# A change to a kernel

A Trainium2 kernel in Tile for eight cores. Each change is traced through the code before it is run; then its result is given, and at the end why.

## The inputs

From the reference program:

~~~python
kernel_name = 'mk_cond_seq_d2_seqx_r8_b96f96'
~~~

The reference program's inputs, by name, type and shape, before any split over the cores:

~~~text
x: bfloat16 [2, 512, 144]
cond_1152: bfloat16 [2, 144]
L0_cond_ln1_w: bfloat16 [144]
L0_cond_ln1_b: bfloat16 [144]
L0_cond_wq: bfloat16 [144, 144]
L0_cond_wk: bfloat16 [144, 144]
L0_cond_wv: bfloat16 [144, 144]
L0_cond_wo: bfloat16 [144, 144]
L0_cond_wo_b: bfloat16 [144]
L0_cond_ln2_w: bfloat16 [144]
L0_cond_ln2_b: bfloat16 [144]
L0_cond_fc1_w: bfloat16 [144, 576]
L0_cond_fc1_b: bfloat16 [576]
L0_cond_fc2_w: bfloat16 [576, 144]
L0_cond_fc2_b: bfloat16 [144]
L0_cond_ada_w: bfloat16 [144, 864]
L0_cond_ada_b: bfloat16 [864]
L1_cond_w_adaln: bfloat16 [144, 864]
L1_cond_b_adaln: bfloat16 [864]
L1_cond_w_qkv: bfloat16 [144, 432]
L1_cond_b_qkv: bfloat16 [432]
L1_cond_w_proj: bfloat16 [144, 144]
L1_cond_b_proj: bfloat16 [144]
L1_cond_w_gate: bfloat16 [144, 4]
L1_cond_w1: bfloat16 [4, 144, 576]
L1_cond_b1: bfloat16 [4, 576]
L1_cond_w2: bfloat16 [4, 576, 144]
L1_cond_b2: bfloat16 [4, 144]
~~~

## The kernel

This version passes the check below.

~~~python
from concourse import mybir, bass
BF = mybir.dt.bfloat16
FP = mybir.dt.float16
F32 = mybir.dt.float32
I32 = mybir.dt.int32
ACT = mybir.ActivationFunctionType
OP = mybir.AluOpType
AX = mybir.AxisListType
ENG = mybir.EngineType
D = 144
H = 16
HD = 9
HID = 576
C2 = 72
NE = 4
LNEXP = "natural_log_exp_and_others"
PAIRS = [(g, hf) for g in range(4) for hf in range(2)]
NSUB = 32
SHIFT = 60.0
RS_LIMIT = 1.0e30
WARM = (7, 0, 2, 1, 1, 1, 2)
def input_shard_spec():
    return {
        "x": ("core_a", None, None),
        "cond_1152": ("core_a", None),
    }
def kernel(tc, ins, outs):
    with (
        tc.tile_pool(name="cst", bufs=1) as cst,
        tc.tile_pool(name="wrk", bufs=2) as wrk,
        tc.tile_pool(name="pbuf", bufs=4) as pbuf,
        tc.tile_pool(name="pss", bufs=2, space=bass.MemoryType.PSUM) as pss,
        tc.tile_pool(name="pst", bufs=2, space=bass.MemoryType.PSUM) as pst,
        tc.tile_pool(name="psq", bufs=1, space=bass.MemoryType.PSUM) as psq,
        tc.tile_pool(name="psa", bufs=1, space=bass.MemoryType.PSUM) as psa,
    ):
        q_v = tc.nc.vector.snap(tc.nc.vector.partition_id() % 4)
        q_p = tc.nc.tensor.snap((tc.nc.tensor.partition_id() % 4) * 128)
        pa_ = tc.nc.scalar.partition_id()
        slots = [tc.nc.scalar.snap((pa_ // 4) * 4 + (pa_ + 1 + i) % 4) for i in range(3)]
        with tc.manual_schedule(engines={ENG.PE, ENG.DVE, ENG.Activation, ENG.Pool, ENG.SP}):
            body(tc, ins, outs, cst, wrk, pbuf, pss, pst, psq, psa, q_v, q_p, slots)
def body(tc, ins, outs, cst, wrk, pbuf, pss, pst, psq, psa, q_v, q_p, slots):
    nc = tc.nc
    out = outs[0]
    V, S, G, PE, SP = nc.vector, nc.scalar, nc.gpsimd, nc.tensor, nc.sync
    def T(shape, dt=FP, name=None):
        return cst.tile(shape, dt, name=name)
    def s_tile():
        return pss.tile([128, 1024], F32, name="s", tag="s")
    def st_tile(dt=F32):
        if dt == F32:
            return pst.tile([128, 512], F32, name="st", tag="st")
        return pst.tile([128, 1024], FP, name="sth", tag="st")
    def pq_tile():
        return psq.tile([128, 512], F32, name="pq", tag="pq")
    def acc_tile():
        return psa.tile([128, 512], F32, name="acc", tag="acc")
    row = lambda ap: ap.rearrange("(o n) -> o n", o=1)
    colv = lambda ap: ap.rearrange("(c p) -> p c", p=C2)
    k72 = lambda ap: ap.rearrange("(c p) n -> p c n", p=C2)
    def kr(c):
        return C2 + 1 if c == 0 else C2
    xall = T([128, 4, D], BF, name="xall")
    cT = T([C2, 2], BF, name="cT")
    ada0 = T([C2 + 1, 2, 6 * D], BF, name="ada0")
    ada1 = T([C2 + 1, 2, 6 * D], BF, name="ada1")
    wq0 = T([C2, 2, D], BF, name="wq0")
    wk0 = T([C2, 2, D], BF, name="wk0")
    wv0 = T([128, 2, D], BF, name="wv0")
    lnp = T([C2, 4, 2], BF, name="lnp")
    wo0 = T([C2 + 1, 2, D], BF, name="wo0")
    f1 = T([128, 2, HID], BF, name="f1")
    f2 = T([128, 5, D], BF, name="f2")
    wqkv = T([128, 2, 3 * D], BF, name="wqkv")
    wo1 = T([C2 + 1, 2, D], BF, name="wo1")
    wg = T([C2, 2, NE], BF, name="wg")
    w1 = T([128, 2, NE, HID], BF, name="w1")
    w2 = T([128, NE, 5, D], BF, name="w2")
    ident = T([128, 128], name="ident")
    G.memset(ident[:], 0.0)
    G.affine_select(
        out=ident[:], in_=ident[:], compare_op=OP.not_equal, fill=1.0, base=0, pattern=[[-1, 128]],
        channel_multiplier=1,
    )
    G.memset(f1[64:128].rearrange("p c n -> p (c n)").bitcast(F32), 0.0)
    G.memset(wqkv[64:128].rearrange("p c n -> p (c n)").bitcast(F32), 0.0)
    V.memset(wv0[64:128].rearrange("p c n -> p (c n)").bitcast(F32), 0.0)
    adw0 = k72(ins["L0_cond_ada_w"][:, :])
    SP.dma_start(out=xall[:], in_=ins["x"][0].rearrange("(p q) d -> p q d", q=4))
    S.dma_start(out=cT[:], in_=colv(ins["cond_1152"][0]))
    SP.dma_start(out=ada0[0:C2, :, 0 : 2 * D], in_=adw0[:, :, 0 : 2 * D])
    S.preload_act_table_set(LNEXP)
    SP.dma_start(out=lnp[:, 0, :], in_=colv(ins["L0_cond_ln1_w"][:]))
    SP.dma_start(out=ada0[C2 : C2 + 1, 0, :], in_=row(ins["L0_cond_ada_b"][:]))
    SP.dma_start(out=lnp[:, 1, :], in_=colv(ins["L0_cond_ln1_b"][:]))
    SP.dma_start(out=wk0[:], in_=k72(ins["L0_cond_wk"][:, :]))
    SP.dma_start(out=wq0[:], in_=k72(ins["L0_cond_wq"][:, :]))
    SP.dma_start(out=wv0[0:C2], in_=k72(ins["L0_cond_wv"][:, :]))
    SP.dma_start(out=ada0[0:C2, :, 2 * D :], in_=adw0[:, :, 2 * D :])
    SP.dma_start(out=lnp[:, 2, :], in_=colv(ins["L0_cond_ln2_w"][:]))
    SP.dma_start(out=lnp[:, 3, :], in_=colv(ins["L0_cond_ln2_b"][:]))
    SP.dma_start(out=wo0[0:C2], in_=k72(ins["L0_cond_wo"][:, :]))
    SP.dma_start(out=wo0[C2 : C2 + 1, 0, :], in_=row(ins["L0_cond_wo_b"][:]))
    SP.dma_start(out=f1[0:C2], in_=k72(ins["L0_cond_fc1_w"][:, :]))
    SP.dma_start(out=f1[C2 : C2 + 1, 0, :], in_=row(ins["L0_cond_fc1_b"][:]))
    SP.dma_start(out=f2[:, 0:4, :], in_=ins["L0_cond_fc2_w"][0:512, :].rearrange("(k p) n -> p k n", p=128))
    SP.dma_start(out=f2[0:64, 4, :], in_=ins["L0_cond_fc2_w"][512:576, :])
    SP.dma_start(out=f2[64:65, 4, :], in_=row(ins["L0_cond_fc2_b"][:]))
    SP.dma_start(out=ada1[0:C2], in_=k72(ins["L1_cond_w_adaln"][:, :]))
    SP.dma_start(out=ada1[C2 : C2 + 1, 0, :], in_=row(ins["L1_cond_b_adaln"][:]))
    SP.dma_start(out=wqkv[0:C2], in_=k72(ins["L1_cond_w_qkv"][:, :]))
    SP.dma_start(out=wqkv[C2 : C2 + 1, 0, :], in_=row(ins["L1_cond_b_qkv"][:]))
    SP.dma_start(out=wo1[0:C2], in_=k72(ins["L1_cond_w_proj"][:, :]))
    SP.dma_start(out=wo1[C2 : C2 + 1, 0, :], in_=row(ins["L1_cond_b_proj"][:]))
    SP.dma_start(out=wg[:], in_=k72(ins["L1_cond_w_gate"][:, :]))
    for e in range(NE):
        SP.dma_start(
            out=w2[:, e, 0:4, :], in_=ins["L1_cond_w2"][e, 0:512, :].rearrange("(k p) n -> p k n", p=128)
        )
    SP.dma_start(out=w2[0:64, :, 4, :], in_=ins["L1_cond_w2"][:, 512:576, :].rearrange("e p n -> p e n"))
    SP.dma_start(out=w2[64:65, :, 4, :], in_=ins["L1_cond_b2"][:, :].rearrange("(o e) n -> o e n", o=1))
    zt = T([128, 512], name="zt")
    V.memset(zt[:].bitcast(F32), 0.0)
    ident_one = T([128, 1], name="ident_one")
    V.memset(ident_one[:], 1.0)
    sc = T([C2 + 1, 2], name="sc")
    V.memset(sc[64 : C2 + 1, :], 1.0)
    hmask = T([128, 4, NSUB], name="hmask")
    G.memset(hmask[:], 1.0 / 3.0)
    G.affine_select(
        out=hmask[:], in_=hmask[:], compare_op=OP.is_ge, fill=0.0, base=0, pattern=[[-32, 4], [0, NSUB]],
        channel_multiplier=1,
    )
    G.affine_select(
        out=hmask[:], in_=hmask[:], compare_op=OP.is_ge, fill=0.0, base=HD - 1, pattern=[[32, 4], [0, NSUB]],
        channel_multiplier=-1,
    )
    bmask = T([128, 4], name="bmask")
    G.memset(bmask[:], 1.0)
    G.affine_select(
        out=bmask[:], in_=bmask[:], compare_op=OP.is_ge, fill=0.0, base=0, pattern=[[-32, 4]], channel_multiplier=1
    )
    G.affine_select(
        out=bmask[:], in_=bmask[:], compare_op=OP.is_ge, fill=0.0, base=31, pattern=[[32, 4]], channel_multiplier=-1
    )
    wkp = [T([128, 2, H, 32], BF, name="wkp%d" % l) for l in range(2)]
    wqp = [T([128, 2, H, 32], BF, name="wqp%d" % l) for l in range(2)]
    sB = T([C2 + 1, 2, 128], name="sB")
    eps = T([128, 2], F32, name="eps")
    V.memset(eps[:, 0:1], 1e-5)
    V.memset(eps[:, 1:2], 1e-6)
    z32 = lambda t: t[:].rearrange("p c h d -> p (c h d)").bitcast(F32)
    V.memset(z32(wkp[0]), 0.0)
    V.memset(wkp[0][64 : C2 + 1, 0, :, HD], 3.0)
    V.memset(wkp[0][64 : C2 + 1, 0, :, HD + 1], -3.0 * SHIFT)
    V.memset(wkp[0][64:C2, 0, :, HD : HD + 2], 0.0)
    G.memset(z32(wqp[0]), 0.0)
    G.memset(wqp[0][64 : C2 + 1, 0, :, HD + 1], 1.0)
    G.memset(wqp[0][64:C2, 0, :, HD + 1], 0.0)
    hT0 = T([128, 2, 512], name="hT0")
    def hpad(eng, t, c1=True):
        f32 = lambda ap: ap.bitcast(F32)
        eng.memset(f32(t[64:128, :, :].rearrange("p c n -> p (c n)")), 0.0)
        if c1:
            eng.memset(t[64 : C2 + 1, 0, :], 1.0)
    hpad(V, hT0)
    Ms = [T([128, 4, 4, 32], name="M%d" % l) for l in range(2)]
    for m_ in Ms:
        G.memset(m_[:].rearrange("p a b c -> p (a b c)").bitcast(F32), 0.0)
    xh = T([128, 4, D], name="xh")
    xown = T([128, 1, D], F32, name="xown")
    sl8 = T([C2, 8, 2], F32, name="sl8")
    V.memset(sl8[:], 0.0)
    V.tensor_copy(sl8[:, 6:7, 0:1], sl8[:, bass.ds(q_v, 1), 1:2])
    for i in range(3):
        S.copy(sl8[:, 7:8, 0:1], sl8[:, bass.ds(slots[i], 1), 1:2])
    mv = T([128, 4, 2], F32, name="mv0")
    rs0 = T([128, 4], F32, name="rs0")
    sts6 = T([128, 4, 6], F32, name="sts6")
    cc_ = T([C2, 2], F32, name="cc_")
    se = T([C2, 2], F32, name="se")
    V.tensor_scalar(out=cc_[:], in0=cT[:], scalar1=-80.0, scalar2=None, op0=OP.max)
    S.activation(se[:], cc_[:], ACT.Exp, scale=-1.0)
    V.bn_stats(sts6[:, 0, :], xall[:, 0, :])
    V.bn_stats(sts6[:, 1, :], xall[:, 1, :])
    V.tensor_scalar(out=se[:], in0=se[:], scalar1=1.0, scalar2=None, op0=OP.add)
    V.bn_stats(sts6[:, 2, :], xall[:, 2, :])
    V.reciprocal(se[:], se[:])
    V.bn_stats(sts6[:, 3, :], xall[:, 3, :])
    V.tensor_tensor(out=sc[0:C2, :], in0=se[:], in1=cT[:], op=OP.mult)
    for j in range(4):
        V.bn_aggr(mv[:, j, :], sts6[:, j, :])
    def rstd(dst, var, n, e):
        t = wrk.tile([128, 4], F32, name="lnv")
        S.activation(t[:, 0:n], var, ACT.Ln, bias=eps[:, e : e + 1])
        S.activation(dst, t[:, 0:n], ACT.Exp, scale=-0.5)
    rstd(rs0[:], mv[:, :, 1], 4, 0)
    def mod_cols(ada, idx, p, o):
        for i in idx:
            for cc in range(2):
                for kc in range(2):
                    k = kr(kc)
                    PE.matmul(
                        p[0:C2, o : o + 1], ada[0:k, kc, i * D + cc * C2 : i * D + (cc + 1) * C2], sc[0:k, kc : kc + 1],
                        start=(kc == 0), stop=(kc == 1),
                    )
                o += 1
    A0 = T([C2, 2, 2], F32, name="A0")
    B0 = T([C2, 2, 2], F32, name="B0")
    def affine0(l, p):
        V.scalar_tensor_tensor(out=A0[:, l, :], in0=p[0:C2, 2:4], scalar=1.0, in1=lnp[:, 2 * l, :], op0=OP.add, op1=OP.mult)
        V.scalar_tensor_tensor(out=B0[:, l, :], in0=p[0:C2, 2:4], scalar=1.0, in1=lnp[:, 2 * l + 1, :], op0=OP.add, op1=OP.mult)
        V.tensor_tensor(out=B0[:, l, :], in0=p[0:C2, 0:2], in1=B0[:, l, :], op=OP.add)
    acc = acc_tile()
    def warm(n, cols=512):
        for _ in range(n):
            PE.matmul(
                acc[:, 512 - cols : 512], zt[:, 0:128], zt[:, 0:cols], start=False, stop=True, skip_group_check=True
            )
    def acc_zero():
        PE.matmul(acc[:, :], zt[:, 0:128], zt[:, :], start=True, stop=True, skip_group_check=True)
    acc_zero()
    PE.matmul(
        acc[:, 384:512], zt[:, 0:128], zt[:, bass.ds(q_p, 128)], start=False, stop=True, skip_group_check=True
    )
    warm(WARM[0])
    pm = s_tile()
    mod_cols(ada0, (0, 1), pm, 0)
    wpad = lambda w: w.rearrange("p c (h d) -> p c h d", d=HD)
    G.tensor_copy(wkp[0][0:C2, :, :, 0:HD], wpad(wk0[:]))
    def norm0(eng, j):
        eng.tensor_scalar(
            out=xh[:, j, :], in0=xall[:, j, :], scalar1=mv[:, j, 0:1], scalar2=rs0[:, j : j + 1],
            op0=OP.subtract, op1=OP.mult,
        )
    pts = [st_tile(FP), st_tile(FP)]
    nmr = T([128, 1], F32, name="nmr")
    V.scalar_tensor_tensor(
        out=nmr[:], in0=mv[:, 3, 0:1], scalar=-1.0, in1=rs0[:, 3:4], op0=OP.mult, op1=OP.mult
    )
    for j in range(3):
        norm0(V, j)
    S.activation(xh[:, 3, :], xall[:, 3, :], ACT.Identity, scale=rs0[:, 3:4], bias=nmr[:])
    G.tensor_copy(wqp[0][0:C2, :, :, 0:HD], wpad(wq0[:]))
    affine0(0, pm)
    warm(2)
    for j in range(4):
        for c in range(2):
            PE.transpose(pts[c][0:C2, j * 128 : (j + 1) * 128], xh[:, j, c * C2 : (c + 1) * C2], ident[:])
    V.tensor_scalar(
        out=hT0[0:C2, 0, :], in0=pts[0][0:C2, 0:512], scalar1=A0[:, 0, 0:1], scalar2=B0[:, 0, 0:1], op0=OP.mult, op1=OP.add
    )
    V.tensor_copy(xown[:], xall[:, bass.ds(q_v, 1), :])
    S.activation(hT0[0:C2, 1, :], pts[1][0:C2, 0:512], ACT.Identity, bias=B0[:, 0, 1:2], scale=A0[:, 0, 1:2])
    vh = T([128, 4, H, 10], name="vh")
    oT = T([C2 + 1, 2, 128], name="oT")
    h2 = T([128, 2, 128], name="h2")
    hm = T([128, 5, 128], name="hm")
    hO1 = T([128, 2, 128], name="hO1")
    lg = T([128, 8], F32, name="lg")
    hme = T([128, NE, 5, 128], name="hme")
    kT = T([128, 4, 512], name="kT")
    qT = T([128, 4, 128], name="qT")
    g_sb = [T([128, 2, D], F32, name="g%d" % l) for l in range(2)]
    wo_f = [T([C2 + 1, 2, D], name="wof%d" % l) for l in range(2)]
    f2_f = T([128, 5, D], name="f2f")
    w2_f = T([128, NE, 5, D], name="w2f")
    G.tensor_copy(sB[0 : C2 + 1, :, :], sc[:, :].unsqueeze(2).to_broadcast([C2 + 1, 2, 128]))
    G.memset(vh[:, :, :, HD], 1.0)
    G.memset(oT[64 : C2 + 1, 0, :], 1.0)
    h4 = T([128, 2, 128], name="h4")
    hT1 = T([128, 2, 3, 128], name="hT1")
    G.memset(w1[64:128, 0].rearrange("p e n -> p (e n)").bitcast(F32), 0.0)
    G.memset(w1[64:128, 1].rearrange("p e n -> p (e n)").bitcast(F32), 0.0)
    for c in range(2):
        SP.dma_start(
            out=w1[0:C2, c, :, :], in_=ins["L1_cond_w1"][:, c * C2 : (c + 1) * C2, :].rearrange("e p h -> p e h")
        )
    SP.dma_start(out=w1[C2 : C2 + 1, 0, :, :], in_=ins["L1_cond_b1"][:, :].rearrange("(o e) h -> o e h", o=1))
    hpad(G, h2)
    hpad(G, hO1)
    hpad(G, h4)
    G.memset(hT1[64:128].rearrange("p c i n -> p (c i n)").bitcast(F32), 0.0)
    G.memset(hm[64:65, 4, :], 1.0)
    G.memset(lg[:], -3.0e38)
    G.memset(hme[64:65, :, 4, :], 1.0)
    def gates(ada, l, p):
        for n, i in enumerate((2, 5)):
            for kc in range(2):
                k = kr(kc)
                PE.matmul(
                    p[:, n * D : (n + 1) * D], sB[0:k, kc, :], ada[0:k, kc, i * D : (i + 1) * D],
                    start=(kc == 0), stop=(kc == 1),
                )
    def fold_wo(wo, l):
        G.tensor_tensor(out=wo_f[l][:, 0, :], in0=wo[:, 0, :], in1=g_sb[l][0 : C2 + 1, 0, :], op=OP.mult)
        G.tensor_tensor(out=wo_f[l][0:C2, 1, :], in0=wo[0:C2, 1, :], in1=g_sb[l][0:C2, 0, :], op=OP.mult)
    def fold_w2(dst, src, l):
        for k in range(5):
            n = 128 if k < 4 else 65
            G.tensor_tensor(out=dst[0:n, k, :], in0=src[0:n, k, :], in1=g_sb[l][0:n, 1, :], op=OP.mult)
    accv = acc[:, 0:160].rearrange("p (h d) -> p h d", d=10)
    r_ = T([128, H], F32, name="r_")
    o_ = T([128, H, HD], name="o_")
    o2 = o_[:].rearrange("p h d -> p (h d)")
    wcol = lambda w, c, g: w[:, c, 4 * g : 4 * g + 4, :].rearrange("p h d -> p (h d)")
    third = 1.0 / 3.0
    def qmm(L, pq, gs, q_rhs):
        for g in gs:
            for c in range(2):
                PE.matmul(
                    pq[:, g * 128 : (g + 1) * 128], wcol(wqp[L], c, g), q_rhs(c, 128),
                    start=(g == 0 and c == 0), stop=(g == 3 and c == 1), skip_group_check=True,
                )
    def kmm(L, dst, g, rhs):
        for c in range(2):
            PE.matmul(dst, wcol(wkp[L], c, g), rhs(c, 128), start=(c == 0), stop=(c == 1))
    kms = [T([128, 4, 4, NSUB], name="km%d" % l) for l in range(2)]
    def kmask(L, src, g, n):
        V.tensor_tensor(
            out=kms[L][:, g : g + n, :, :], in0=src.unsqueeze(2).to_broadcast([128, n, 4, NSUB]),
            in1=hmask[:].unsqueeze(1).to_broadcast([128, n, 4, NSUB]), op=OP.mult,
        )
    def ssub(L, dst, g):
        PE.matmul(
            dst, qT[:, g, :], kms[L][:, g, :, :].rearrange("p h k -> p (h k)"), start=True, stop=True,
        )
    def redsub(M, src, g, n):
        V.tensor_reduce(
            out=M[:, g : g + n, :, HD].rearrange("p a b -> p (a b)"), in_=src[:, 0 : n * 4 * NSUB].rearrange("p (h k) -> p h k", k=NSUB),
            axis=AX.X, op=OP.max, negate=True,
        )
    def mmm(M, pq, g):
        PE.matmul(
            pq[:, g * 128 : (g + 1) * 128], M[:, g, :, :].rearrange("p a b -> p (a b)"), ident[:],
            start=False, stop=True, skip_group_check=True,
        )
    def qdiag(dst, src, g):
        V.tensor_tensor(
            out=dst[:, g, :, :], in0=src.unsqueeze(1).to_broadcast([128, 4, 128]),
            in1=bmask[:].unsqueeze(2).to_broadcast([128, 4, 128]), op=OP.mult,
        )
    def st_mm(unit, qA):
        t = s_tile()
        for b, (g, kb) in enumerate(unit):
            PE.matmul(
                t[:, b * 512 : (b + 1) * 512], kT[:, g, kb * 128 : (kb + 1) * 128],
                qA[:, g, :, :].rearrange("p h q -> p (h q)"), start=True, stop=True,
            )
        return t
    def expu(t, n=2, split=False):
        P = pbuf.tile([128, 1024], BF, name="Pu", tag="Pu")
        if split:
            S.activation(P[:, 0:512], t[:, 0:512], ACT.Exp)
            S.activation(P[:, 512:1024], t[:, 512:1024], ACT.Exp)
        else:
            S.activation(P[:, 0 : n * 512], t[:, 0 : n * 512], ACT.Exp)
        return P
    def pv(unit, P):
        for b, (g, kb) in enumerate(unit):
            for r in range(4):
                h = 4 * g + r
                PE.matmul(
                    accv[:, h, :], P[:, b * 512 + r * 128 : b * 512 + (r + 1) * 128], vh[:, kb, h, :],
                    start=False, stop=True, skip_group_check=True,
                )
    def norm_v(c):
        hs = slice(8 * c, 8 * c + 8)
        V.reciprocal(r_[:, hs], accv[:, hs, HD])
        V.tensor_tensor(
            out=o_[:, hs, :], in0=accv[:, hs, 0:HD], in1=r_[:, hs].unsqueeze(2).to_broadcast([128, 8, HD]), op=OP.mult
        )
    def tr_c(c):
        po = st_tile(FP)
        PE.transpose(po[0:C2, 0:128], o2[:, c * C2 : (c + 1) * C2], ident[:])
        V.tensor_copy(oT[0:C2, c, :], po[0:C2, 0:128])
    def proj(L, pp, c):
        k = kr(c)
        PE.matmul(pp[:, 0:D], oT[0:k, c, :], wo_f[L][0:k, c, :], start=(c == 0), stop=(c == 1))
    x1s = [T([128, D], F32, name="x1_%d" % l) for l in range(2)]
    def resid(L, pp):
        xres = xown[:] if L == 0 else x2[:].unsqueeze(1)
        V.tensor_tensor(out=x1s[L][:].unsqueeze(1), in0=pp[:, 0:D].unsqueeze(1), in1=xres, op=OP.add)
    def tail(L, pp):
        rm = T([128, 1], F32, name="rm%d" % L)
        ub = T([128, 1], name="ub%d" % L)
        fl = T([1, 1], I32, name="fl%d" % L)
        norm_v(1)
        V.tensor_reduce(out=rm[:], in_=accv[:, :, HD], axis=AX.X, op=OP.max)
        po = st_tile(FP)
        PE.transpose(po[0:C2, 0:128], o2[:, C2:D], ident[:])
        V.tensor_scalar(out=ub[:], in0=rm[:], scalar1=RS_LIMIT, scalar2=None, op0=OP.is_gt)
        V.tensor_copy(oT[0:C2, 1, :], po[0:C2, 0:128])
        proj(L, pp, 1)
        pf_ = st_tile()
        PE.matmul(pf_[0:1, 0:1], ub[:], ident_one[:], start=True, stop=True)
        resid(L, pp)
        warm(WARM[2])
        ln_stats(L, lambda: V.tensor_copy(fl[:], pf_[0:1, 0:1]))
        v = nc.values_load(fl[0:1, 0:1], engines=[ENG.PE, ENG.DVE, ENG.Activation], min_val=0, max_val=128)
        ln_rstd(L, L)
        with tc.If(v != 0):
            attention_exact(L)
            ln_stats(L)
            ln_rstd(L, L)
    mvb = [T([128, 2], F32, name="mvb%d" % l) for l in range(3)]
    rsb = [T([128, 1], F32, name="rsb%d" % l) for l in range(3)]
    def ln_stats(L, mid=None):
        st = wrk.tile([128, 6], F32, name="st6")
        V.bn_stats(st[:], (x1s[L] if L < 2 else x2)[:])
        if mid is not None:
            mid()
        V.bn_aggr(mvb[L][:], st[:])
    def ln_rstd(L, e):
        rstd(rsb[L][:], mvb[L][:, 1:2], 1, e)
    def ln_apply(L, dst, A, B, act, wm=0):
        x = x1s[L] if L < 2 else x2
        xb = wrk.tile([128, D], FP, name="xb")
        V.tensor_scalar(out=xb[:], in0=x[:], scalar1=mvb[L][:, 0:1], scalar2=rsb[L][:, 0:1], op0=OP.subtract, op1=OP.mult)
        warm(wm)
        p = [st_tile(FP), st_tile(FP)]
        for c in range(2):
            PE.transpose(p[c][0:C2, 0:128], xb[:, c * C2 : (c + 1) * C2], ident[:])
        for c in range(2):
            if c == 1 and act:
                S.activation(dst[0:C2, 1, :], p[1][0:C2, 0:128], ACT.Identity, bias=B[:, 1:2], scale=A[:, 1:2])
            else:
                V.tensor_scalar(
                    out=dst[0:C2, c, :], in0=p[c][0:C2, 0:128], scalar1=A[:, c : c + 1], scalar2=B[:, c : c + 1],
                    op0=OP.mult, op1=OP.add,
                )
    def attention_exact(L):
        Mx = T([128, 4, 4, 32], name="Mx%d" % L)
        qm = T([128, 4, 4, 128], name="qm%d" % L)
        qx = T([128, 4, 4, 128], name="qx%d" % L)
        V.memset(Mx[:].rearrange("p a b c -> p (a b c)").bitcast(F32), 0.0)
        acc_zero()
        for g in range(4):
            qdiag(qm, qT[:, g, :], g)
            for hf in range(2):
                s = s_tile()
                for i in range(2):
                    PE.matmul(
                        s[:, i * 512 : (i + 1) * 512], qm[0:128, g, 2 * hf + i, :], kT[:, g, :], start=True, stop=True
                    )
                V.tensor_reduce(
                    out=Mx[:, g, 2 * hf : 2 * hf + 2, HD], in_=s[:].rearrange("p (a b) -> p a b", a=2),
                    axis=AX.X, op=OP.max, negate=True,
                )
            pq = st_tile()
            PE.matmul(
                pq[:, 0:128], Mx[:, g, :, :].rearrange("p a b -> p (a b)"), ident[:], start=True, stop=True,
            )
            qdiag(qx, pq[:, 0:128], g)
            V.tensor_tensor(out=qx[:, g, :, :], in0=qx[:, g, :, :], in1=qm[:, g, :, :], op=OP.add)
            for i in range(2):
                unit = ((g, 2 * i), (g, 2 * i + 1))
                pv(unit, expu(st_mm(unit, qx)))
        pp = st_tile()
        for c in range(2):
            norm_v(c)
            tr_c(c)
            proj(L, pp, c)
        resid(L, pp)
    every = T([C2 + 1, 8, 256], name="every")
    groups = [list(range(8))]
    A1 = T([C2, 2, 2], F32, name="A1")
    B1 = T([C2, 2, 2], F32, name="B1")
    x2 = T([128, D], F32, name="x2")
    q0 = lambda c, k: hT0[0:k, c, bass.ds(q_p, 128)]
    q1 = lambda c, k: hO1[0:k, c, :]
    with tc.collective(replica_groups=groups, shared_outs=[every[:]], sems=1) as cc:
        (recv,) = cc.sems
        M = Ms[0]
        h0 = lambda lo, hi: lambda c, k: hT0[0:k, c, lo:hi]
        ka = s_tile()
        kmm(0, ka[:, 0:256], 0, h0(0, 256))
        pq = pq_tile()
        qmm(0, pq, (0,), q0)
        kmm(0, ka[:, 512:768], 0, h0(256, 512))
        kmask(0, ka[:, 0:NSUB].unsqueeze(1), 0, 1)
        S.copy(qT[:, 0, :], pq[:, 0:128])
        V.tensor_scalar(out=kT[:, 0, 0:256], in0=ka[:, 0:256], scalar1=third, scalar2=None, op0=OP.mult)
        ss = st_tile()
        ssub(0, ss[:, 0 : 4 * NSUB], 0)
        redsub(M, ss, 0, 1)
        S.mul(kT[:, 0, 256:512], ka[:, 512:768], third)
        k1 = st_tile()
        kmm(0, k1[:], 1, h0(0, 512))
        mmm(M, pq, 0)
        qA = T([128, 4, 4, 128], name="qA0")
        qdiag(qA, pq[:, 0:128], 0)
        va = s_tile()
        for j in range(4):
            dst = va[:, j * D : (j + 1) * D] if j < 3 else va[:, 512 : 512 + D]
            for c in range(2):
                PE.matmul(dst, hT0[:, c, j * 128 : (j + 1) * 128], wv0[:, c, :], start=(c == 0), stop=(c == 1))
        kmask(0, k1[:, 0:NSUB].unsqueeze(1), 1, 1)
        S.mul(kT[:, 1, :], k1[:], third)
        S.copy(
            vh[:, 0:3, :, 0:HD].rearrange("p a h d -> p (a h) d"), va[:, 0 : 3 * D].rearrange("p (a d) -> p a d", d=HD)
        )
        V.tensor_copy(vh[:, 3, :, 0:HD], va[:, 512 : 512 + D].rearrange("p (a d) -> p a d", d=HD))
        qmm(0, pq, (1, 2, 3), q0)
        warm(WARM[6])
        units = [((g, 2 * i), (g, 2 * i + 1)) for g in range(4) for i in range(2)]
        P = {}
        t = st_mm(units[0], qA)
        S.copy(qT[:, 1:4, :].rearrange("p a b -> p (a b)"), pq[:, 128:512])
        P[0] = expu(t, split=True)
        ss = st_tile()
        ssub(0, ss[:, 0 : 4 * NSUB], 1)
        redsub(M, ss, 1, 1)
        k2 = st_tile()
        kmm(0, k2[:], 2, h0(0, 512))
        mmm(M, pq, 1)
        qdiag(qA, pq[:, 128:256], 1)
        P[1] = expu(st_mm(units[1], qA))
        kmask(0, k2[:, 0:NSUB].unsqueeze(1), 2, 1)
        V.tensor_scalar(out=kT[:, 2, :], in0=k2[:], scalar1=third, scalar2=None, op0=OP.mult)
        P[2] = expu(st_mm(units[2], qA))
        ss = st_tile()
        ssub(0, ss[:, 0 : 4 * NSUB], 2)
        redsub(M, ss, 2, 1)
        gm = st_tile()
        gates(ada0, 0, gm)
        mod_cols(ada0, (3, 4), gm, 2 * D)
        pv(units[0], P[0])
        mmm(M, pq, 2)
        qdiag(qA, pq[:, 256:384], 2)
        V.tensor_copy(g_sb[0][:].rearrange("p a b -> p (a b)"), gm[:, 0 : 2 * D])
        affine0(1, gm[:, 2 * D : 2 * D + 4])
        fold_wo(wo0, 0)
        fold_w2(f2_f, f2, 0)
        P[3] = expu(st_mm(units[3], qA))
        k3 = st_tile()
        kmm(0, k3[:], 3, h0(0, 512))
        kmask(0, k3[:, 0:NSUB].unsqueeze(1), 3, 1)
        V.tensor_scalar(out=kT[:, 3, :], in0=k3[:], scalar1=third, scalar2=None, op0=OP.mult)
        pv(units[1], P[1])
        ss = st_tile()
        ssub(0, ss[:, 0 : 4 * NSUB], 3)
        redsub(M, ss, 3, 1)
        P[4] = expu(st_mm(units[4], qA))
        pv(units[2], P[2])
        mmm(M, pq, 3)
        qdiag(qA, pq[:, 384:512], 3)
        pm3 = pq_tile()
        gates(ada1, 1, pm3)
        mod_cols(ada1, (0, 1, 3, 4), pm3, 2 * D)
        P[5] = expu(st_mm(units[5], qA))
        pv(units[3], P[3])
        norm_v(0)
        P[6] = expu(st_mm(units[6], qA))
        pv(units[4], P[4])
        tr_c(0)
        pp = st_tile()
        P[7] = expu(st_mm(units[7], qA), split=True)
        proj(0, pp, 0)
        S.copy(g_sb[1][:].rearrange("p a b -> p (a b)"), pm3[:, 0 : 2 * D])
        pv(units[5], P[5])
        pv(units[6], P[6])
        pv(units[7], P[7])
        tail(0, pp)
        S.preload_act_table(ACT.Gelu)
        ln_apply(0, h2, A0[:, 1, :], B0[:, 1, :], False, WARM[3])
        for l in range(2):
            o = 2 * D + 4 * l
            V.tensor_scalar(out=A1[:, l, :], in0=pm3[0:C2, o + 2 : o + 4], scalar1=1.0, scalar2=None, op0=OP.add)
            V.tensor_copy(B1[:, l, :], pm3[0:C2, o : o + 2])
        pf1 = s_tile()
        for k in range(5):
            n = 128 if k < 4 else 64
            o = k * 128 if k < 2 else 512 + (k - 2) * 128
            for c in range(2):
                kk = 128
                PE.matmul(
                    pf1[0:n, o : o + 128], f1[0:kk, c, k * 128 : k * 128 + n], h2[0:kk, c, :],
                    start=(c == 0), stop=(c == 1),
                )
        S.activation(hm[:, 0:2, :].rearrange("p a b -> p (a b)"), pf1[:, 0:256], ACT.Gelu)
        S.activation(hm[:, 2:4, :].rearrange("p a b -> p (a b)"), pf1[:, 512:768], ACT.Gelu)
        S.activation(hm[0:64, 4, :], pf1[0:64, 768:896], ACT.Gelu)
        S.preload_act_table_set(LNEXP)
        pf = st_tile()
        for k in range(5):
            kk = 128 if k < 4 else 65
            PE.matmul(pf[:, 0:D], hm[0:kk, k, :], f2_f[0:kk, k, :], start=(k == 0), stop=(k == 4))
        V.tensor_tensor(out=x2[:], in0=pf[:, 0:D], in1=x1s[0][:], op=OP.add)
        ln_stats(2)
        ln_rstd(2, 1)
        ln_apply(2, hO1, A1[:, 0, :], B1[:, 0, :], True, WARM[4])
        for w, off, isk in ((wkp[1], D, True), (wqp[1], 0, False)):
            G.memset(z32(w), 0.0)
            if isk:
                G.memset(w[64 : C2 + 1, 0, :, HD], 3.0)
                G.memset(w[64 : C2 + 1, 0, :, HD + 1], -3.0 * SHIFT)
            else:
                G.memset(w[64 : C2 + 1, 0, :, HD + 1], 1.0)
            src = wqkv[:, :, off : off + D].rearrange("p c (h d) -> p c h d", d=HD)
            G.memset(w[64:C2, 0, :, HD : HD + 2], 0.0)
            G.tensor_copy(w[0 : C2 + 1, 0, :, 0:HD], src[0 : C2 + 1, 0])
            G.tensor_copy(w[0:C2, 1, :, 0:HD], src[0:C2, 1])
        cc.remote_dma_broadcast_einops(
            every[:], hO1[0 : C2 + 1].rearrange("p c n -> p (c n)"), remote_sem=recv, repeat="R p f -> S p R f"
        )
        cc.wait_inc(recv, 16, acquire=[every[:]])
    fin = T([128, 8, D], BF, name="fin")
    with tc.collective(replica_groups=groups, shared_outs=[fin[:]], sems=1) as cc:
        (recv,) = cc.sems
        M = Ms[1]
        wv = wqkv[:, :, 2 * D :]
        acc_zero()
        pq = pq_tile()
        kos = [st_tile(), st_tile()]
        kovs = [k_[:, 0:256].rearrange("p (a b) -> p a b", a=2) for k_ in kos]
        for b in range(2):
            kmm(1, kos[0][:, b * 128 : (b + 1) * 128], b, q1)
        qmm(1, pq, (0, 1), q1)
        S.copy(qT[:, 0:2, :].rearrange("p a b -> p (a b)"), pq[:, 0:256])
        kmask(1, kovs[0][:, :, 0:NSUB], 0, 2)
        S.mul(kT[:, 0:2, 0:128], kovs[0], third)
        for b in range(2):
            kmm(1, kos[1][:, b * 128 : (b + 1) * 128], 2 + b, q1)
        kmask(1, kovs[1][:, :, 0:NSUB], 2, 2)
        S.mul(kT[:, 2:4, 0:128], kovs[1], third)
        ss = st_tile()
        for b in range(2):
            ssub(1, ss[:, b * 4 * NSUB : (b + 1) * 4 * NSUB], b)
        redsub(M, ss, 0, 2)
        qmm(1, pq, (2, 3), q1)
        S.copy(qT[:, 2:4, :].rearrange("p a b -> p (a b)"), pq[:, 256:512])
        va = s_tile()
        vmm = lambda dst, lhs: [
            PE.matmul(dst, lhs(c, 128), wv[:, c, :], start=(c == 0), stop=(c == 1)) for c in range(2)
        ]
        vmm(va[:, 0:D], q1)
        qA = T([128, 4, 4, 128], name="qA1")
        for b in range(2):
            mmm(M, pq, b)
        qdiag(qA, pq[:, 0:128], 0)
        ss = st_tile()
        for b in range(2):
            ssub(1, ss[:, b * 4 * NSUB : (b + 1) * 4 * NSUB], 2 + b)
        redsub(M, ss, 2, 2)
        qdiag(qA, pq[:, 128:256], 1)
        V.tensor_copy(vh[:, 0, :, 0:HD], va[:, 0:D].rearrange("p (a d) -> p a d", d=HD))
        for b in range(2):
            mmm(M, pq, 2 + b)
        for i in range(3):
            S.copy(
                hT1[0 : C2 + 1, :, i, :].unsqueeze(1),
                every[:, bass.ds(slots[i], 1), :].rearrange("p o (c n) -> p o c n", c=2),
            )
        fold_wo(wo1, 1)
        for e in range(NE):
            fold_w2(w2_f[:, e], w2[:, e], 1)
        units = [
            ((0, 0),), ((1, 0), (2, 0)), ((3, 0), (0, 1)), ((0, 2), (0, 3)), ((1, 1), (1, 2)), ((1, 3), (2, 1)),
            ((2, 2), (2, 3)), ((3, 1), (3, 2)), ((3, 3),),
        ]
        oth = lambda c, k: hT1[0:k, c, :, :].rearrange("p i n -> p (i n)")
        P = {}
        def su(u):
            P[u] = expu(st_mm(units[u], qA), len(units[u]))
        def kother(g):
            k_ = st_tile()
            kmm(1, k_[:, 0:384], g, oth)
            V.tensor_scalar(out=kT[:, g, 128:512], in0=k_[:, 0:384], scalar1=third, scalar2=None, op0=OP.mult)
        su(0)
        kother(0)
        qdiag(qA, pq[:, 256:384], 2)
        su(1)
        qdiag(qA, pq[:, 384:512], 3)
        vb = st_tile()
        for i in range(3):
            vmm(vb[:, i * D : (i + 1) * D], lambda c, k: hT1[0:k, c, i, :])
        su(2)
        pv(units[0], P[0])
        kother(1)
        V.tensor_copy(
            vh[:, 1:4, :, 0:HD].rearrange("p a h d -> p (a h) d"), vb[:, 0 : 3 * D].rearrange("p (a d) -> p a d", d=HD)
        )
        su(3)
        pv(units[1], P[1])
        kother(2)
        su(4)
        pv(units[2], P[2])
        kother(3)
        su(5)
        pv(units[3], P[3])
        su(6)
        pv(units[4], P[4])
        su(7)
        pv(units[5], P[5])
        norm_v(0)
        su(8)
        pv(units[6], P[6])
        tr_c(0)
        pp = st_tile()
        proj(1, pp, 0)
        pv(units[7], P[7])
        pv(units[8], P[8])
        tail(1, pp)
        S.preload_act_table(ACT.Gelu_apprx_tanh)
        ln_apply(1, h4, A1[:, 1, :], B1[:, 1, :], False, WARM[5])
        m8 = T([128, 8], F32, name="m8")
        nb = T([128, 1], F32, name="nb")
        tg = T([128, NE], F32, name="tg")
        cw = T([128, NE], F32, name="cw")
        w1f = w1[:].rearrange("p c e h -> p c (e h)")
        tl = st_tile()
        for e in range(NE):
            for c in range(2):
                kk = 128
                PE.matmul(
                    tl[0:64, e * 128 : (e + 1) * 128], w1f[0:kk, c, e * HID + 512 : (e + 1) * HID], h4[0:kk, c, :],
                    start=(c == 0), stop=(c == 1),
                )
        pg = pq_tile()
        for c in range(2):
            PE.matmul(pg[:, 0:NE], h4[0:C2, c, :], wg[:, c, :], start=(c == 0), stop=(c == 1))
        V.tensor_copy(lg[:, 0:NE], pg[:, 0:NE])
        V.max(out=m8[:], in_=lg[:])
        V.tensor_scalar(out=nb[:], in0=m8[:, 0:1], scalar1=m8[:, 1:2], scalar2=-0.5, op0=OP.add, op1=OP.mult)
        S.activation(hme[0:64, :, 4, :], tl[0:64, :].rearrange("p (e n) -> p e n", e=NE), ACT.Gelu_apprx_tanh)
        mains = []
        for e in range(NE):
            if e % 2 == 0:
                mt = s_tile()
            m = mt[:, (e % 2) * 512 : (e % 2 + 1) * 512]
            for k in range(4):
                for c in range(2):
                    kk = 128
                    PE.matmul(
                        m[:, k * 128 : (k + 1) * 128], w1f[0:kk, c, e * HID + k * 128 : e * HID + (k + 1) * 128],
                        h4[0:kk, c, :], start=(c == 0), stop=(c == 1),
                    )
            mains.append(m)
        y = x1s[1]
        for e in range(NE):
            S.activation(hme[:, e, 0:4, :].rearrange("p a b -> p (a b)"), mains[e], ACT.Gelu_apprx_tanh)
            if e == 0:
                S.activation(tg[:], lg[:, 0:NE], ACT.Tanh, bias=nb[:, 0:1])
                V.tensor_scalar(out=tg[:], in0=tg[:], scalar1=0.5, scalar2=0.5, op0=OP.mult, op1=OP.add)
                V.scalar_tensor_tensor(
                    out=cw[:], in0=lg[:, 0:NE], scalar=m8[:, 1:2], in1=tg[:], op0=OP.is_ge, op1=OP.mult
                )
            pb = st_tile()
            for k in range(5):
                kk = 128 if k < 4 else 65
                PE.matmul(pb[:, 0:D], hme[0:kk, e, k, :], w2_f[0:kk, e, k, :], start=(k == 0), stop=(k == 4))
            ny = T([128, D], F32 if e < 3 else BF, name="y_%d" % e)
            V.scalar_tensor_tensor(
                out=ny[:], in0=pb[:, 0:D], scalar=cw[:, e : e + 1], in1=y[:], op0=OP.mult, op1=OP.add
            )
            y = ny
        cc.remote_dma_broadcast_einops(fin[:], y[:], remote_sem=recv, repeat="R p f -> S p R f")
        cc.wait_inc(recv, 16, acquire=[fin[:]])
        for b in range(2):
            (SP if b == 0 else S).dma_start(
                out=out[b].rearrange("(p q) d -> p q d", q=4), in_=fin[:, 4 * b : 4 * b + 4, :]
            )
~~~

## The check

Each version is built for the chip and then run in the instruction-level simulator with its race detector on. The run must end, and the outputs must be finite and agree with the reference within bounds. A version can fail by a data race, a semaphore race, a deadlock, NaN or inf, wrong values, a read of memory that it has not written, or a refusal by the build. The simulator fills memory that was never written with NaN and refuses most reads of bytes that still belong to an earlier tile. Tile gives a tile its slot at its first write; tiles of one tag take their slots in the order in which the code first writes them, while other ready work may be reordered; a deadlock over slots is found when the kernel is built.

## Change 1, to the kernel above

~~~diff
--- before.py
+++ after.py
@@ -17,8 +17,9 @@
 PAIRS = [(g, hf) for g in range(4) for hf in range(2)]
 NSUB = 32
 SHIFT = 60.0
+ONE2 = 0.0078278780
 RS_LIMIT = 1.0e30
-WARM = (7, 0, 2, 1, 1, 1, 2)
+WARM = (7, 0, 2, 0, 1, 0, 2, 1)
 def input_shard_spec():
     return {
         "x": ("core_a", None, None),
@@ -85,6 +86,11 @@
     )
     G.memset(f1[64:128].rearrange("p c n -> p (c n)").bitcast(F32), 0.0)
     G.memset(wqkv[64:128].rearrange("p c n -> p (c n)").bitcast(F32), 0.0)
+    zt = T([128, 512], name="zt")
+    V.memset(zt[:].bitcast(F32), 0.0)
+    sl8 = T([C2, 8, 2], F32, name="sl8")
+    V.memset(sl8[:], 0.0)
+    V.tensor_copy(sl8[:, 6:7, 0:1], sl8[:, bass.ds(q_v, 1), 1:2])
     V.memset(wv0[64:128].rearrange("p c n -> p (c n)").bitcast(F32), 0.0)
     adw0 = k72(ins["L0_cond_ada_w"][:, :])
     SP.dma_start(out=xall[:], in_=ins["x"][0].rearrange("(p q) d -> p q d", q=4))
@@ -120,8 +126,6 @@
         )
     SP.dma_start(out=w2[0:64, :, 4, :], in_=ins["L1_cond_w2"][:, 512:576, :].rearrange("e p n -> p e n"))
     SP.dma_start(out=w2[64:65, :, 4, :], in_=ins["L1_cond_b2"][:, :].rearrange("(o e) n -> o e n", o=1))
-    zt = T([128, 512], name="zt")
-    V.memset(zt[:].bitcast(F32), 0.0)
     ident_one = T([128, 1], name="ident_one")
     V.memset(ident_one[:], 1.0)
     sc = T([C2 + 1, 2], name="sc")
@@ -164,15 +168,11 @@
         eng.memset(f32(t[64:128, :, :].rearrange("p c n -> p (c n)")), 0.0)
         if c1:
             eng.memset(t[64 : C2 + 1, 0, :], 1.0)
-    hpad(V, hT0)
     Ms = [T([128, 4, 4, 32], name="M%d" % l) for l in range(2)]
     for m_ in Ms:
         G.memset(m_[:].rearrange("p a b c -> p (a b c)").bitcast(F32), 0.0)
     xh = T([128, 4, D], name="xh")
     xown = T([128, 1, D], F32, name="xown")
-    sl8 = T([C2, 8, 2], F32, name="sl8")
-    V.memset(sl8[:], 0.0)
-    V.tensor_copy(sl8[:, 6:7, 0:1], sl8[:, bass.ds(q_v, 1), 1:2])
     for i in range(3):
         S.copy(sl8[:, 7:8, 0:1], sl8[:, bass.ds(slots[i], 1), 1:2])
     mv = T([128, 4, 2], F32, name="mv0")
@@ -182,6 +182,8 @@
     se = T([C2, 2], F32, name="se")
     V.tensor_scalar(out=cc_[:], in0=cT[:], scalar1=-80.0, scalar2=None, op0=OP.max)
     S.activation(se[:], cc_[:], ACT.Exp, scale=-1.0)
+    for c in range(2):
+        S.copy(hT0[64:128, c, :], zt[64:128, :])
     V.bn_stats(sts6[:, 0, :], xall[:, 0, :])
     V.bn_stats(sts6[:, 1, :], xall[:, 1, :])
     V.tensor_scalar(out=se[:], in0=se[:], scalar1=1.0, scalar2=None, op0=OP.add)
@@ -191,6 +193,7 @@
     V.tensor_tensor(out=sc[0:C2, :], in0=se[:], in1=cT[:], op=OP.mult)
     for j in range(4):
         V.bn_aggr(mv[:, j, :], sts6[:, j, :])
+    V.memset(hT0[64 : C2 + 1, 0, :].bitcast(F32), ONE2)
     def rstd(dst, var, n, e):
         t = wrk.tile([128, 4], F32, name="lnv")
         S.activation(t[:, 0:n], var, ACT.Ln, bias=eps[:, e : e + 1])
@@ -221,10 +224,10 @@
     def acc_zero():
         PE.matmul(acc[:, :], zt[:, 0:128], zt[:, :], start=True, stop=True, skip_group_check=True)
     acc_zero()
+    warm(WARM[0])
     PE.matmul(
         acc[:, 384:512], zt[:, 0:128], zt[:, bass.ds(q_p, 128)], start=False, stop=True, skip_group_check=True
     )
-    warm(WARM[0])
     pm = s_tile()
     mod_cols(ada0, (0, 1), pm, 0)
     wpad = lambda w: w.rearrange("p c (h d) -> p c h d", d=HD)
@@ -251,7 +254,6 @@
     V.tensor_scalar(
         out=hT0[0:C2, 0, :], in0=pts[0][0:C2, 0:512], scalar1=A0[:, 0, 0:1], scalar2=B0[:, 0, 0:1], op0=OP.mult, op1=OP.add
     )
-    V.tensor_copy(xown[:], xall[:, bass.ds(q_v, 1), :])
     S.activation(hT0[0:C2, 1, :], pts[1][0:C2, 0:512], ACT.Identity, bias=B0[:, 0, 1:2], scale=A0[:, 0, 1:2])
     vh = T([128, 4, H, 10], name="vh")
     oT = T([C2 + 1, 2, 128], name="oT")
@@ -475,32 +477,35 @@
         M = Ms[0]
         h0 = lambda lo, hi: lambda c, k: hT0[0:k, c, lo:hi]
         ka = s_tile()
+        kb_ = s_tile()
+        warm(WARM[7])
         kmm(0, ka[:, 0:256], 0, h0(0, 256))
         pq = pq_tile()
         qmm(0, pq, (0,), q0)
-        kmm(0, ka[:, 512:768], 0, h0(256, 512))
+        kmm(0, kb_[:, 0:256], 0, h0(256, 512))
         kmask(0, ka[:, 0:NSUB].unsqueeze(1), 0, 1)
         S.copy(qT[:, 0, :], pq[:, 0:128])
         V.tensor_scalar(out=kT[:, 0, 0:256], in0=ka[:, 0:256], scalar1=third, scalar2=None, op0=OP.mult)
         ss = st_tile()
         ssub(0, ss[:, 0 : 4 * NSUB], 0)
         redsub(M, ss, 0, 1)
-        S.mul(kT[:, 0, 256:512], ka[:, 512:768], third)
+        S.mul(kT[:, 0, 256:512], kb_[:, 0:256], third)
         k1 = st_tile()
         kmm(0, k1[:], 1, h0(0, 512))
-        mmm(M, pq, 0)
-        qA = T([128, 4, 4, 128], name="qA0")
-        qdiag(qA, pq[:, 0:128], 0)
         va = s_tile()
         for j in range(4):
             dst = va[:, j * D : (j + 1) * D] if j < 3 else va[:, 512 : 512 + D]
             for c in range(2):
                 PE.matmul(dst, hT0[:, c, j * 128 : (j + 1) * 128], wv0[:, c, :], start=(c == 0), stop=(c == 1))
+        mmm(M, pq, 0)
+        qA = T([128, 4, 4, 128], name="qA0")
+        qdiag(qA, pq[:, 0:128], 0)
         kmask(0, k1[:, 0:NSUB].unsqueeze(1), 1, 1)
         S.mul(kT[:, 1, :], k1[:], third)
         S.copy(
             vh[:, 0:3, :, 0:HD].rearrange("p a h d -> p (a h) d"), va[:, 0 : 3 * D].rearrange("p (a d) -> p a d", d=HD)
         )
+        V.tensor_copy(xown[:], xall[:, bass.ds(q_v, 1), :])
         V.tensor_copy(vh[:, 3, :, 0:HD], va[:, 512 : 512 + D].rearrange("p (a d) -> p a d", d=HD))
         qmm(0, pq, (1, 2, 3), q0)
         warm(WARM[6])
~~~

### Trace

1. The hunks, in order.
   - Constants: `ONE2 = 0.0078278780` is new. `WARM` gains index 7 (value 1), and indices 3 and 5 become 0.
   - `zt` and `sl8`, with their memsets and the `q_v` copy, move up to just before the `wv0` memset; the old `zt` and `sl8` lines go.
   - `hpad(V, hT0)` is removed. Two ScalarE copies `S.copy(hT0[64:128, c, :], zt[64:128, :])` and a later `V.memset(hT0[64 : C2 + 1, 0, :].bitcast(F32), ONE2)` replace it.
   - `warm(WARM[0])` moves before the `q_p` matmul on `acc`.
   - The `xown` copy moves to after the `vh` ScalarE copy.
   - `kb_ = s_tile()` is new (PSUM tag `s`, two slots), with `warm(WARM[7])`. The second half of the group-0 keys goes to `kb_[:, 0:256]`.
   - `mmm(M, pq, 0)`, `qA` and `qdiag` move after the `va` matmuls.

2. Moved `zt` and `sl8`. `V.memset(sl8[:], 0.0)` writes all of `sl8` before `sl8[:, bass.ds(q_v, 1), 1:2]` reads it, and the later three ScalarE copies from `slots` still come after. `zt` is written before the ScalarE copies and before `acc_zero()`. No early read appears.

3. `warm` order on `acc`. `acc_zero()` still comes first with `start=True` over all 512 columns. Every following warm matmul adds 0·0, including the new one from `WARM[7]`, which precedes the first `pv`. `WARM[3]` and `WARM[5]` at 0 give empty loops in `ln_apply`. Sum unchanged.

4. Could the extra `s` tile deadlock the two slots? The order of first writes is `pm`, `ka`, `kb_`, `va`, then the unit tiles.
   - `ka` takes the slot beside `pm`. `kb_` takes `pm`'s slot, which `affine0(0, pm)` frees earlier on VectorE.
   - `va` needs `ka` freed. Its readers are `kmask(0, ka...)` and the `kT[:, 0, 0:256]` scaling, both on VectorE ahead of `redsub`, needing `kmm` and, for `kmask`, `hmask`. The PE reaches `va` after `ssub` and `kmm(..., 1, ...)`.
   - `units[0]` needs `kb_` freed by `S.mul(kT[:, 0, 256:512], kb_[:, 0:256], third)`, which waits only on an earlier PE matmul.
   - `units[1]` needs `va` freed by its ScalarE and VectorE copies, which wait only on `va` matmuls.
   There is no cycle. The moved `mmm` needs `redsub`, issued earlier on VectorE, and `qdiag` still follows `mmm`.

5. Does moving `xown` leave a read before a write? Its reader is `resid` in `tail(0, pp)`, far later, and `xall` is never rewritten. Closed.

6. New writes to `hT0`. Partitions 64..127 of both chunks get zero from ScalarE. Then `V.memset(hT0[64 : C2 + 1, 0, :].bitcast(F32), ONE2)` writes partitions 64..72 of chunk 0, as 256 fp32 words covering 512 fp16 elements. Partitions 64..71 are later rewritten by the affine `hT0[0:C2, 0, :]`. Partition 72 keeps the memset. The cross-engine overlaps are on a tile that Tile tracks, and the start at partition 64 matches the removed `hpad`. Ordering and legality hold.

7. Is the word in partition 72 two fp16 ones? Two ones are 0x3C003C00. As fp32 its exponent field is 120, so 2^-7 = 0.0078125, and its mantissa is 0x3C00 = 15360. The value is 0.0078125 + 15360/2^30 = 0.0078125 + 0.0000143051 = 0.0078268051.
   The constant is 0.0078278780. Its excess is 0.0000153780; times 2^30 this is 16512.0. The mantissa is 16512 = 0x4080, so the word is 0x3C004080. The printed digits resolve about 0.1 of an ulp (2^-30 = 9.3e-10), so rounding does not account for the gap of 1152.
   The high half 0x3C00 is 1.0. The low half 0x4080 has exponent field 16 and fraction 128/1024: 2 · 1.125 = 2.25. The low half is the even element, so even columns of partition 72 hold 2.25 and odd columns hold 1.0.

8. What does partition 72 feed? `V.memset(wkp[0][64 : C2 + 1, 0, :, HD], 3.0)` and `V.memset(wkp[0][64 : C2 + 1, 0, :, HD + 1], -3.0 * SHIFT)` leave 3 and -180 at row 72. After the factor `third`, an odd key has 1 and -60 in components 9 and 10; an even key has 2.25 and -135.
   `G.memset(wqp[0][64 : C2 + 1, 0, :, HD + 1], 1.0)` gives an odd query 1.0 and an even query 2.25 in component 10. The base `q_p` is a multiple of 128, so parity survives the slice.
   `hmask` keeps only rows 0..8 of each head, so the subset maximum m is computed from the true dot products. `redsub` writes -m to component 9.

9. Scores, with s the scaled dot product.
   - Odd query, odd key: s - m - 60, as designed.
   - Odd query, even key: s - 2.25m - 135.
   - Even query, odd key: s - m - 60·2.25 = s - m - 135.
   - Even query, even key: s - 2.25m - 135·2.25 = s - 2.25m - 303.75.
   For an even query, fp32 exp reaches zero below about -103, so every weight vanishes unless s exceeds the 32-key maximum by more than about 32. Nine-wide heads on layer-normed inputs do not suggest such a gap for every row and head.

10. Following the even query on: `expu` writes zeros to `Pu`, and `pv` adds zeros, so `accv[:, h, HD]` is 0. `V.reciprocal(r_[:, hs], accv[:, hs, HD])` gives inf, and the `norm_v` multiply forms 0·inf = NaN. The fallback tests `rm` with `OP.is_gt` against 1e30 on a maximum of row sums; zero does not trip it, and `attention_exact` would use the same `kT` component 10 anyway. NaN then enters `oT`, the projection and `x1s[0]`, and spreads onward.

11. Weighing. Slots, orders, first writes and operand legality all close. The deciding fault is the constant, met on every schedule: half the queries of layer 0 lose their whole softmax row and divide by zero. Finite wrong values, from attention skewed to odd keys, would be the result only if the dot products kept those rows alive. The forecast is inf and then NaN in layer 0's normalisation.

Verdict before the run: it produces NaN or inf (chance of passing: 4 in 100).

### Result

The version produced NaN or inf.

~~~text
concourse.bass_interp.WorkerFailure: Worker process crashed during simulation: 1 (exit code 1), 2 (exit code 1), 3 (exit code 1), 4 (exit code 1), 5 (exit code 1), 6 (exit code 1), 7 (exit code 1), 8 (exit code 1)
Worker 1 raised bass_rust.NonfiniteError: r__327 has 4608 nonfinite elements, 50%
(The other workers' errors are in this exception's `raised`, and on stderr.)
~~~

## Trying a fix

Step 7 found this fault and step 10 its end: `r__327` is `r_`. Broadcast in `norm_v` it has 128·8·9 = 9216 elements, and 64 even queries give 4608, the 50%. The repair must supply the word 0x3C003C00, which is 0.007826805114746094; only `ONE2` needs changing.

~~~diff
--- before.py
+++ after.py
@@ -18,5 +18,5 @@
 NSUB = 32
 SHIFT = 60.0
-ONE2 = 0.0078278780
+ONE2 = 0.007826805114746094
 RS_LIMIT = 1.0e30
 WARM = (7, 0, 2, 0, 1, 0, 2, 1)
~~~

The new constant is exactly 2^-7 + 15360/2^30, so both halves of each word in partition 72 are 1.0 and every score keeps its -60 shift. No tile, slot or order changes. The remaining risk is a second fault that the NaN hid, in the two-slot rotation with `kb_` or the moved `mmm`; the trace's steps 2 to 6 find none. Chance of passing: 93 in 100.

The patched version passed the check.

The run passed, so the exact word closes the fault and nothing hidden behind it fails the check; the patched version was not run on a chip. The patch cures the fault and gives up no part of the change. An fp16 memset of 1.0 on the same rows, as `hpad` wrote it, would also serve; no run tested that, nor any hunk of the change alone.

## Why change 1 failed

The rule comes from the code's bitcast and the number formats: an fp32 fill seen as fp16 puts one half of its word in each of two neighbouring columns, so all 32 bits must be right. Before the change, `eng.memset(t[64 : C2 + 1, 0, :], 1.0)` in `hpad` wrote fp16 ones directly.

On a chip the harm is shown by the printed code (not run): the constant and its offsets are the same there, half the layer-0 queries lose their softmax row, and their zero sums do not trip the fallback, since `OP.is_gt` looks only for a sum above `RS_LIMIT`.

The trace in hindsight. The forecast was right. Step 7 decided it, and steps 8 to 10 carry its 2.25 correctly to the reciprocal.

One side claim in step 4 is false: it says the copies freeing `va` "wait only on `va` matmuls". The VectorE copy of `vh[:, 3, ...]` also stands behind `qdiag(qA, pq[:, 0:128], 0)`, which needs `mmm(M, pq, 0)`. That matmul precedes the unit matmuls on the PE, so no cycle follows, and the patched version passed with this order.

Step 10's aside on `attention_exact` shows less than its "anyway" suggests. That arm does read component 10, but `Mx` holds the negated maximum over the full scores with that component included, so it makes up for the large offset. The arm is simply not entered.

Step 9 guessed at the size of the dot products. The message's 50% settles that doubt for the heads read: the even rows' sums vanished.

To carry over. When a fill of 16-bit ones is replaced by a wider memset through a bitcast, decode the constant to its bits and check both halves, then follow each half to every operand that the filled row feeds.
